# Replacing the second semaphore wait before the variance aggregation in the shared normalisation routine with a small vector-engine write to a scratch column

A Trainium2 kernel in raw Bass, reviewed for correctness before it was run.

## The reference

~~~python
import numpy as np
import jax
import jax.numpy as jnp
def _softmax(x, axis=-1):
    return jax.nn.softmax(x, axis=axis)
def _gelu(x):
    return jax.nn.gelu(x, approximate=True)
def _silu(x):
    return jax.nn.silu(x)
def _sigmoid(x):
    return jax.nn.sigmoid(x)
def _layernorm(x, axis=-1, eps=1e-05):
    m = jnp.mean(x, axis=axis, keepdims=True)
    v = jnp.var(x, axis=axis, keepdims=True)
    return (x - m) / jnp.sqrt(v + eps)
def _scatter_add(tgt, idx, src, axis=0):
    return tgt.at[idx].add(src)
def _segment_sum(src, seg, n):
    return jax.ops.segment_sum(src, seg, n)
kernel_name = 'mk_xattn_ffn_d2_seqx_r4_aa91db'
def setup_inputs(seed: int=0):
    np.random.seed(seed)
    _w = jnp.asarray
    def _rec_inputs():
        import jax
        import jax.numpy as jnp
        _rk = jax.random.key(seed)
        x = -0.0005207 + 1.001 * jax.random.normal(jax.random.fold_in(_rk, 1), (4, 512, 256), jnp.float32)
        _lenS = 512 - jax.random.randint(jax.random.fold_in(_rk, 7), (4,), 0, max(1, 512 // 4) + 1, jnp.int32)
        _lenS2 = 1024 - jax.random.randint(jax.random.fold_in(_rk, 8), (4,), 0, max(1, 1024 // 4) + 1, jnp.int32)
        _ctx_1024P = jax.random.normal(jax.random.fold_in(_rk, 11), (4, 16, 256), jnp.float32)
        _ctx_1024c = jax.random.dirichlet(jax.random.fold_in(_rk, 511), 0.3 * jnp.ones((16,), jnp.float32), (4, 1024))
        _ctx_1024t = jnp.einsum('bsk,bkd->bsd', _ctx_1024c, _ctx_1024P)
        _ctx_1024t = _ctx_1024t * jax.lax.rsqrt(jnp.mean(jnp.square(_ctx_1024t)) + 1e-12) * 0.953939
        ctx_1024 = -1.52775e-05 + 0.999936 * (_ctx_1024t + 0.3 * jax.random.normal(jax.random.fold_in(_rk, 611), (4, 1024, 256), jnp.float32))
        return (x, ctx_1024)
    x, ctx_1024 = _rec_inputs()
    def _L0_xattn_setup():
        import jax, jax.numpy as jnp
        import numpy as np
        DIM = 256
        HEADS = 16
        DHEAD = 64
        INNER = HEADS * DHEAD
        EPS = 1e-05
        def layer_norm(x, g, b):
            mu = jnp.mean(x, axis=-1, keepdims=True)
            var = jnp.mean(jnp.square(x - mu), axis=-1, keepdims=True)
            return (x - mu) * jax.lax.rsqrt(var + EPS) * g + b
        def apply_rope(x, cos, sin):
            d2 = x.shape[-1] // 2
            x1, x2 = (x[..., :d2], x[..., d2:])
            return jnp.concatenate([x1 * cos - x2 * sin, x2 * cos + x1 * sin], axis=-1)
        key = jax.random.key(seed)
        ks = jax.random.split(key, 10)
        B, N, S = (8, 64, 1024)
        latents = jax.random.normal(ks[0], (B, N, DIM), dtype=jnp.float32)
        context = jax.random.normal(ks[1], (B, S, DIM), dtype=jnp.float32)
        cos = jax.random.uniform(ks[2], (S, DHEAD // 2), dtype=jnp.float32)
        sin = jax.random.uniform(ks[3], (S, DHEAD // 2), dtype=jnp.float32)
        init = lambda k, shp, fan_in: jax.random.normal(k, shp, dtype=jnp.float32) / np.sqrt(fan_in)
        return {'latents': latents, 'context': context, 'cos': cos, 'sin': sin, 'ln_lat_g': jnp.ones((DIM,), jnp.float32), 'ln_lat_b': jnp.zeros((DIM,), jnp.float32), 'ln_ctx_g': jnp.ones((DIM,), jnp.float32), 'ln_ctx_b': jnp.zeros((DIM,), jnp.float32), 'Wq': init(ks[4], (DIM, INNER), DIM), 'Wkv': init(ks[5], (DIM, 2 * INNER), DIM), 'Wo': init(ks[6], (INNER, DIM), INNER), 'bo': jnp.zeros((DIM,), jnp.float32)}
    _L0_xattn_all = _L0_xattn_setup()
    _L0_xattn_in = {k: v for k, v in _L0_xattn_all.items() if k in ('cos', 'sin', 'ln_lat_g', 'ln_lat_b', 'ln_ctx_g', 'ln_ctx_b', 'Wq', 'Wkv', 'Wo', 'bo')}
    del _L0_xattn_all
    def _L0_ffn_setup():
        import jax, jax.numpy as jnp
        import numpy as np
        B, S, D, E = (2, 512, 256, 8)
        key = jax.random.key(seed)
        ks = jax.random.split(key, 5)
        x = jax.random.normal(ks[0], (B, S, D), dtype=jnp.float32)
        router_w = jax.random.normal(ks[1], (E, D), dtype=jnp.float32) * 0.02
        router_b = jnp.zeros((E,), dtype=jnp.float32)
        expert_w = jax.random.normal(ks[2], (E, D, D), dtype=jnp.float32) * 0.02
        expert_b = jnp.zeros((E, D), dtype=jnp.float32)
        return {'x': x, 'router_w': router_w, 'router_b': router_b, 'expert_w': expert_w, 'expert_b': expert_b}
    _L0_ffn_all = _L0_ffn_setup()
    _L0_ffn_in = {k: v for k, v in _L0_ffn_all.items() if k in ('router_w', 'router_b', 'expert_w', 'expert_b')}
    del _L0_ffn_all
    def _L1_xattn_setup():
        import jax, jax.numpy as jnp
        import numpy as np
        B, T, S, D, H, DK = (2, 512, 512, 256, 16, 64)
        key = jax.random.key(seed)
        ks = jax.random.split(key, 11)
        s = 1.0 / np.sqrt(D)
        return {'query': jax.random.normal(ks[0], (B, T, D), jnp.float32), 'value': jax.random.normal(ks[1], (B, S, D), jnp.float32), 'key': jax.random.normal(ks[2], (B, S, D), jnp.float32), 'Wq': jax.random.normal(ks[3], (D, H, DK), jnp.float32) * s, 'bq': jnp.zeros((H, DK), jnp.float32), 'Wk': jax.random.normal(ks[4], (D, H, DK), jnp.float32) * s, 'bk': jnp.zeros((H, DK), jnp.float32), 'Wv': jax.random.normal(ks[5], (D, H, DK), jnp.float32) * s, 'bv': jnp.zeros((H, DK), jnp.float32), 'Wo': jax.random.normal(ks[6], (H, DK, D), jnp.float32) * (1.0 / np.sqrt(H * DK)), 'bo': jnp.zeros((D,), jnp.float32)}
    _L1_xattn_all = _L1_xattn_setup()
    _L1_xattn_in = {k: v for k, v in _L1_xattn_all.items() if k in ('Wq', 'bq', 'Wk', 'bk', 'Wv', 'bv', 'Wo', 'bo')}
    del _L1_xattn_all
    def _L1_ffn_setup():
        import jax, jax.numpy as jnp
        import numpy as np
        B, T, D = (4, 512, 256)
        H, DH, E, SEL = (8, 64, 5, 2)
        def _topk_mask(logits, k):
            _, idx = jax.lax.top_k(logits, k)
            return jnp.sum(jax.nn.one_hot(idx, logits.shape[-1], dtype=logits.dtype), axis=-2)
        key = jax.random.key(seed)
        ks = jax.random.split(key, 7)
        s = 0.02
        x = jax.random.normal(ks[0], (B, T, D), dtype=jnp.float32)
        Wq = jax.random.normal(ks[1], (D, H * DH), dtype=jnp.float32) * s
        Wk = jax.random.normal(ks[2], (D, H * DH), dtype=jnp.float32) * s
        Ws = jax.random.normal(ks[3], (D, H * E), dtype=jnp.float32) * s
        Wd = jax.random.normal(ks[4], (D, H * E), dtype=jnp.float32) * s
        Wv = jax.random.normal(ks[5], (E, D, DH), dtype=jnp.float32) * s
        Wo = jax.random.normal(ks[6], (E, DH, D), dtype=jnp.float32) * s
        return {'x': x, 'Wq': Wq, 'Wk': Wk, 'Ws': Ws, 'Wd': Wd, 'Wv': Wv, 'Wo': Wo}
    _L1_ffn_all = _L1_ffn_setup()
    _L1_ffn_in = {k: v for k, v in _L1_ffn_all.items() if k in ('Wq', 'Wk', 'Ws', 'Wd', 'Wv', 'Wo')}
    del _L1_ffn_all
    return {'x': x, 'ctx_1024': ctx_1024, 'L0_xattn_cos': _L0_xattn_in['cos'], 'L0_xattn_sin': _L0_xattn_in['sin'], 'L0_xattn_ln_lat_g': _L0_xattn_in['ln_lat_g'], 'L0_xattn_ln_lat_b': _L0_xattn_in['ln_lat_b'], 'L0_xattn_ln_ctx_g': _L0_xattn_in['ln_ctx_g'], 'L0_xattn_ln_ctx_b': _L0_xattn_in['ln_ctx_b'], 'L0_xattn_Wq': _L0_xattn_in['Wq'], 'L0_xattn_Wkv': _L0_xattn_in['Wkv'], 'L0_xattn_Wo': _L0_xattn_in['Wo'], 'L0_xattn_bo': _L0_xattn_in['bo'], 'L0_ffn_router_w': _L0_ffn_in['router_w'], 'L0_ffn_router_b': _L0_ffn_in['router_b'], 'L0_ffn_expert_w': _L0_ffn_in['expert_w'], 'L0_ffn_expert_b': _L0_ffn_in['expert_b'], 'L1_xattn_Wq': _L1_xattn_in['Wq'], 'L1_xattn_bq': _L1_xattn_in['bq'], 'L1_xattn_Wk': _L1_xattn_in['Wk'], 'L1_xattn_bk': _L1_xattn_in['bk'], 'L1_xattn_Wv': _L1_xattn_in['Wv'], 'L1_xattn_bv': _L1_xattn_in['bv'], 'L1_xattn_Wo': _L1_xattn_in['Wo'], 'L1_xattn_bo': _L1_xattn_in['bo'], 'L1_ffn_Wq': _L1_ffn_in['Wq'], 'L1_ffn_Wk': _L1_ffn_in['Wk'], 'L1_ffn_Ws': _L1_ffn_in['Ws'], 'L1_ffn_Wd': _L1_ffn_in['Wd'], 'L1_ffn_Wv': _L1_ffn_in['Wv'], 'L1_ffn_Wo': _L1_ffn_in['Wo']}
def reference(x, ctx_1024, L0_xattn_cos, L0_xattn_sin, L0_xattn_ln_lat_g, L0_xattn_ln_lat_b, L0_xattn_ln_ctx_g, L0_xattn_ln_ctx_b, L0_xattn_Wq, L0_xattn_Wkv, L0_xattn_Wo, L0_xattn_bo, L0_ffn_router_w, L0_ffn_router_b, L0_ffn_expert_w, L0_ffn_expert_b, L1_xattn_Wq, L1_xattn_bq, L1_xattn_Wk, L1_xattn_bk, L1_xattn_Wv, L1_xattn_bv, L1_xattn_Wo, L1_xattn_bo, L1_ffn_Wq, L1_ffn_Wk, L1_ffn_Ws, L1_ffn_Wd, L1_ffn_Wv, L1_ffn_Wo):
    import jax
    import jax.numpy as jnp
    def _L0_xattn_ref(latents, context, cos, sin, ln_lat_g, ln_lat_b, ln_ctx_g, ln_ctx_b, Wq, Wkv, Wo, bo):
        import jax, jax.numpy as jnp
        import numpy as np
        DIM = 256
        HEADS = 16
        DHEAD = 64
        INNER = HEADS * DHEAD
        EPS = 1e-05
        def layer_norm(x, g, b):
            mu = jnp.mean(x, axis=-1, keepdims=True)
            var = jnp.mean(jnp.square(x - mu), axis=-1, keepdims=True)
            return (x - mu) * jax.lax.rsqrt(var + EPS) * g + b
        def apply_rope(x, cos, sin):
            d2 = x.shape[-1] // 2
            x1, x2 = (x[..., :d2], x[..., d2:])
            return jnp.concatenate([x1 * cos - x2 * sin, x2 * cos + x1 * sin], axis=-1)
        b, n, _ = latents.shape
        s = context.shape[1]
        lat = layer_norm(latents, ln_lat_g, ln_lat_b)
        ctx = layer_norm(context, ln_ctx_g, ln_ctx_b)
        q = (lat @ Wq).reshape(b, n, HEADS, DHEAD).transpose(0, 2, 1, 3)
        kv = ctx @ Wkv
        k, v = jnp.split(kv, 2, axis=-1)
        k = k.reshape(b, s, HEADS, DHEAD).transpose(0, 2, 1, 3)
        v = v.reshape(b, s, HEADS, DHEAD).transpose(0, 2, 1, 3)
        k = apply_rope(k, cos[None, None], sin[None, None])
        scale = DHEAD ** (-0.5)
        attn = jnp.einsum('bhnd,bhsd->bhns', q, k) * scale
        attn = jnp.clip(attn, -11.0, 11.0)
        attn = jax.nn.softmax(attn, axis=-1)
        out = jnp.einsum('bhns,bhsd->bhnd', attn, v)
        out = out.transpose(0, 2, 1, 3).reshape(b, n, INNER)
        return out @ Wo + bo
    def _L0_ffn_ref(x, router_w, router_b, expert_w, expert_b):
        import jax, jax.numpy as jnp
        import numpy as np
        B, S, D, E = (2, 512, 256, 8)
        logits = jnp.einsum('bsd,ed->bse', x, router_w) + router_b
        probs = jax.nn.softmax(logits, axis=-1)
        weights = jnp.max(probs, axis=-1)
        top1 = jnp.argmax(probs, axis=-1)
        y_all = jnp.einsum('bsd,eod->bseo', x, expert_w) + expert_b
        y = jnp.take_along_axis(y_all, top1[:, :, None, None], axis=2)[:, :, 0, :]
        out = y * weights[:, :, None]
        return out
    def _L1_xattn_ref(query, value, key, Wq, bq, Wk, bk, Wv, bv, Wo, bo):
        import jax, jax.numpy as jnp
        import numpy as np
        B, T, S, D, H, DK = (2, 512, 512, 256, 16, 64)
        q = jnp.einsum('btd,dhk->bthk', query, Wq) + bq
        k = jnp.einsum('bsd,dhk->bshk', key, Wk) + bk
        v = jnp.einsum('bsd,dhk->bshk', value, Wv) + bv
        q = q * (1.0 / np.sqrt(DK)).astype(np.float32)
        scores = jnp.einsum('bshk,bthk->bhts', k, q)
        probs = jax.nn.softmax(scores, axis=-1)
        attn = jnp.einsum('bhts,bshk->bthk', probs, v)
        out = jnp.einsum('bthk,hkd->btd', attn, Wo) + bo
        return out
    def _L1_ffn_ref(x, Wq, Wk, Ws, Wd, Wv, Wo):
        import jax, jax.numpy as jnp
        import numpy as np
        B, T, D = (4, 512, 256)
        H, DH, E, SEL = (8, 64, 5, 2)
        def _topk_mask(logits, k):
            _, idx = jax.lax.top_k(logits, k)
            return jnp.sum(jax.nn.one_hot(idx, logits.shape[-1], dtype=logits.dtype), axis=-2)
        e, d, dh = Wv.shape
        h = Wq.shape[1] // dh
        b, t, _ = x.shape
        scale = dh ** (-0.5)
        q = (x @ Wq).reshape(b, t, h, dh).transpose(0, 2, 1, 3)
        k = (x @ Wk).reshape(b, t, h, dh).transpose(0, 2, 1, 3)
        gl_v = (x @ Ws).reshape(b, t, h, e)
        wv = _topk_mask(gl_v, SEL) * jax.nn.sigmoid(gl_v)
        xv = jnp.einsum('btd,edk->btek', x, Wv)
        v = jnp.einsum('bthe,btek->bhtk', wv, xv)
        scores = jnp.einsum('bhid,bhjd->bhij', q * scale, k)
        probs = jax.nn.softmax(scores, axis=-1)
        attn = jnp.einsum('bhij,bhjd->bihd', probs, v)
        gl_o = (x @ Wd).reshape(b, t, h, e)
        mask_o = _topk_mask(gl_o, SEL)
        out = jnp.einsum('bthe,bthk,ekd->btd', mask_o, attn, Wo)
        return out
    x = x + _L0_xattn_ref(_layernorm(x, axis=-1), ctx_1024, L0_xattn_cos, L0_xattn_sin, L0_xattn_ln_lat_g, L0_xattn_ln_lat_b, L0_xattn_ln_ctx_g, L0_xattn_ln_ctx_b, L0_xattn_Wq, L0_xattn_Wkv, L0_xattn_Wo, L0_xattn_bo)
    x = x + _L0_ffn_ref(_layernorm(x, axis=-1), L0_ffn_router_w, L0_ffn_router_b, L0_ffn_expert_w, L0_ffn_expert_b)
    x = x + _L1_xattn_ref(_layernorm(x, axis=-1), ctx_1024, ctx_1024, L1_xattn_Wq, L1_xattn_bq, L1_xattn_Wk, L1_xattn_bk, L1_xattn_Wv, L1_xattn_bv, L1_xattn_Wo, L1_xattn_bo)
    x = x + _L1_ffn_ref(_layernorm(x, axis=-1), L1_ffn_Wq, L1_ffn_Wk, L1_ffn_Ws, L1_ffn_Wd, L1_ffn_Wv, L1_ffn_Wo)
    return x
_drawn_inputs = setup_inputs
def setup_inputs(seed=0):
    import zlib
    import numpy as np
    out = dict(_drawn_inputs(seed))
    spreads = {'L0_xattn_ln_lat_g': (1.0, 0.6),
     'L0_xattn_ln_lat_b': (0.0, 0.54),
     'L0_xattn_ln_ctx_g': (1.0, 0.2),
     'L0_xattn_ln_ctx_b': (0.0, 0.1),
     'L0_xattn_bo': (0.0, 0.1),
     'L0_ffn_router_b': (0.0, 0.282),
     'L0_ffn_expert_b': (0.0, 0.453),
     'L1_xattn_bq': (0.0, 0.425),
     'L1_xattn_bk': (0.0, 0.8),
     'L1_xattn_bv': (0.0, 0.1),
     'L1_xattn_bo': (0.0, 0.1)}
    factors = {'L0_xattn_cos': 5.07, 'L0_xattn_sin': 5.224, 'L1_ffn_Wq': 8.0, 'L1_ffn_Wk': 8.0}
    for name, (base, spread) in spreads.items():
        noise = np.random.default_rng([zlib.crc32(name.encode()), seed]).standard_normal(out[name].shape)
        drawn = base * np.exp(spread * noise) if base else spread * noise
        out[name] = jnp.asarray(drawn.astype(out[name].dtype))
    for name, factor in factors.items():
        out[name] = (out[name] * factor).astype(out[name].dtype)
    return out
~~~

## The kernel before

This version passed the check below.

Parts that the change does not touch are left out, as marked.

~~~python
from contextlib import ExitStack, contextmanager
from math import exp
import concourse.bass as bass
from concourse import mybir
P = 128
D = 256
NQ = 512
QT = NQ // P
DH = 64
EPS = 1e-5
CLIP = 11.0
SCALE = DH ** -0.5
EXPERTS = 5
ROUTED = 8
AHEAD = 2
class Count:
    def __init__(self):
        self.turns, self.here = 0, 0
    @property
    def value(self):
        return self.turns + self.here
class Place:
    UNITS = ("turn", "gate", "kv", "k", "kT", "q", "max", "shift", "sum", "back", "mixT", "out")
    KINDS = UNITS + ("norm_x", "norm_c", "split", "top", "biases")
# ... lines 25 to 33 left out
    @property
    def ring(self):
        return self.units.here % 2
    def passed(self, item):
        kind = item[0]
        if kind in self.UNITS:
            self.bank[self.ring].here += 1
            self.units.here += 1
        if kind == "end":
            self.attends.here += 1
        elif kind in self.n:
            self.n[kind].here += 1
        if kind == "max" and item[4]:
            self.n["top"].here += 1
    def mark(self):
        return [bank.value for bank in self.bank]
@contextmanager
def turns(eng, trips, place, plans):
    dry = Place()
    for plan in plans:
        for item in plan:
            dry.passed(item)
    gain = [count.here for count in dry.counts()]
    assert gain[0] % 2 == 0, "a turn leaves the ring's banks in step"
    was = [(count.turns, count.here) for count in place.counts()]
    with eng.Fori(0, trips) as i:
        for count, k in zip(place.counts(), gain):
            if k:
                count.turns = count.turns + i * k
        yield i
        for count, k, (_, here) in zip(place.counts(), gain, was):
            assert count.here == here + k
    for count, k, (turned, here) in zip(place.counts(), gain, was):
        count.turns, count.here = turned, here + trips * k
def attend_order(NC):
    order = []
    for c in range(NC):
        order.append([("S", 0, c)] + ([("soft", 1, c - 1)] if c else []))
        order.append([("S", 1, c), ("soft", 0, c)])
        if c:
            order += [[("AV", c - 1, 0)], [("AV", c - 1, 1)]]
    order.append([("soft", 1, NC - 1)])
    return order + [[("AV", NC - 1, 0)], [("AV", NC - 1, 1), ("end",)]]
def prepare_order(kind, KT):
    if kind == "self":
        units = [("vslice",), ("k",), ("q",)]
    else:
        units = [("kv", t) for t in range(KT // 2)] + [("q",)] + [("kT", i) for i in range(KT // 4)]
    if kind == "latent":
        return units
    if kind == "cross":
        units = [("biases",)] + units
    halves = KT // 4
    maxima = [[("max", h, qt, i, (qt, i) == (QT - 1, halves - 1)) for qt in range(QT) for i in range(halves)]
              for h in range(2)]
    mid = len(maxima[1]) // 2
    return units + maxima[0] + maxima[1][:mid] + [("shift", 0)] + maxima[1][mid:] + [("shift", 1)]
def step_plan(kind, KT, attend, prepare, finish, split=False):
    first = [("split",)] if split else []
    finishing = [("sum",)] + ([("back",)] if kind == "self" else []) if finish else []
    preparing = prepare_order(kind, KT) if prepare else []
    if not attend:
        return first + finishing + preparing
    if not preparing:
        preparing = [(), ()] + [()] * 12
    between = preparing[:2] + finishing[:1] + preparing[2:4] + finishing[1:] + preparing[4:]
    order = attend_order(KT // 2)
    plan, given = first, 0
    for i, items in enumerate(order):
        until = (i + 1) * len(between) // len(order)
        plan = plan + items + [item for item in between[given:until] if item]
        given = until
    return plan
def normalise(nc, dve, tiles, sems, src, dst, n, base, rounds):
    ALU = mybir.AluOpType
    stats, mv, varr, rstd, newton = tiles
    norm_steps, var_ready, rsqrt_ready = sems
    for t in range(n):
        nc.vector.bn_stats(stats[:, t, :], src(t)).then_inc(norm_steps, 1)
    dve.wait_ge(norm_steps, base + n)
    dve.wait_ge(norm_steps, n)
    for t in range(n):
        nc.vector.bn_aggr(mv[:, t, :], stats[:, t, :]).then_inc(norm_steps, 1)
    dve.wait_ge(norm_steps, base + 2 * n)
    nc.vector.tensor_scalar(varr[:, 0:n], mv[:, 0:n, 1], EPS, None, ALU.add).then_inc(var_ready, 1)
    dve.wait_ge(rsqrt_ready, rounds + 1)
    nc.vector.tensor_tensor(newton[0][:, 0:n], rstd[:, 0:n], rstd[:, 0:n], ALU.mult).then_inc(norm_steps, 1)
    dve.wait_ge(norm_steps, base + (2 * n + 1))
    nc.vector.tensor_tensor(newton[1][:, 0:n], newton[0][:, 0:n], varr[:, 0:n], ALU.mult).then_inc(norm_steps, 1)
    dve.wait_ge(norm_steps, base + (2 * n + 2))
    nc.vector.tensor_scalar(newton[2][:, 0:n], newton[1][:, 0:n], -0.5, 1.5, ALU.mult, ALU.add).then_inc(norm_steps, 1)
    dve.wait_ge(norm_steps, base + (2 * n + 3))
    nc.vector.tensor_tensor(newton[3][:, 0:n], newton[2][:, 0:n], rstd[:, 0:n], ALU.mult).then_inc(norm_steps, 1)
    dve.wait_ge(norm_steps, base + (2 * n + 4))
    for t in range(n):
        nc.vector.tensor_scalar(dst[:, t, :], src(t), mv[:, t, 0:1], newton[3][:, t:t + 1], ALU.subtract, ALU.mult)\
          .then_inc(norm_steps, 1)
def rank_experts(nc, stepped, logits, rank, over, count):
    ALU = mybir.AluOpType
    stepped(nc.vector.memset(rank[:, :, :, :], 0.0))
    for j in range(count):
        for lo, hi, op in ((0, j, ALU.is_gt), (j + 1, count, ALU.is_ge)):
            if lo < hi:
                shape = [*logits.shape[:3], hi - lo]
                stepped(nc.vector.tensor_tensor(over[:, :, :, lo:hi], logits[:, :, :, j:j + 1].broadcast_to(shape),
                                                logits[:, :, :, lo:hi], op))
                stepped(nc.vector.tensor_tensor(rank[:, :, :, lo:hi], rank[:, :, :, lo:hi], over[:, :, :, lo:hi], ALU.add))
def attention_layer(nc, name, kind, x_in, x_out, context, weights, B, NP, KT):
    fp32, f32r = mybir.dt.float32, mybir.dt.float32r
    ALU, ACT, AX = mybir.AluOpType, mybir.ActivationFunctionType, mybir.AxisListType
    latent, cross, own = kind == "latent", kind == "cross", kind == "self"
    shifted = not latent
    NC = KT // 2
    KEYS = KT * P
    HALVES = KEYS // 512
    HEADS = 2 * NP
    NW = P * len(weights["slices"])
    NV = EXPERTS * DH
    NGATE = NV + 2 * HEADS * EXPERTS
    ROUNDS = 2 if latent else 1
    MAIN = (slice(0, 64), slice(64, 128))
    AUX = (slice(64, 128), slice(0, 64))
    ctx = ExitStack()
    with ctx:
        def sb(label, shape, dt=fp32):
            return ctx.enter_context(nc.sbuf_tensor(f"{name}_{label}", shape, dt))
        def sem(label):
            return ctx.enter_context(nc.semaphore(f"{name}_{label}"))
        X, XN = sb("X", [P, QT, D]), sb("XN", [P, QT, D])
        XTH, XTL = sb("XTH", [P, 2, NQ], f32r), sb("XTL", [P, 2, NQ], f32r)
        staging = [sb(f"staging{i}", [P, 512]) for i in range(2)]
        WRAW = sb("WRAW", [P, 2, NW])
        WH = [sb(f"WH{i}", [P, 2, NW], f32r) for i in range(2)]
        WL = [sb(f"WL{i}", [P, 2, NW], f32r) for i in range(2)]
        S1 = [sb(f"S1{i}", [P, 2, KEYS], f32r) for i in range(2)]
        S2 = [sb(f"S2{i}", [P, 2, KEYS], f32r) for i in range(2)] if shifted else S1
        Q1 = [sb(f"Q1{i}", [P, 2, NQ], f32r) for i in range(2)]
        Q2 = [sb(f"Q2{i}", [P, 2, NQ], f32r) for i in range(2)]
        probs = [[sb(f"probs{h}{i}", [P, 2, NQ]) for i in range(2)] for h in range(2)]
        acc = [sb(f"acc{h}", [P, 2, NQ]) for h in range(2)]
        folded = [sb(f"folded{h}", [P, NQ]) for h in range(2)]
        recip = sb("recip", [P, NQ])
        ident, ones = sb("ident", [P, P]), sb("ones", [P, DH])
        neghalf, scale = sb("neghalf", [P, KT]), sb("scale", [P, 2])
        stats, mv = sb("stats", [P, KT, 6]), sb("mv", [P, KT, 2])
        varr, rstd = sb("varr", [P, KT]), sb("rstd", [P, KT])
        newton = [sb(f"newton{i}", [P, KT]) for i in range(4)]
        prime, primes = sb("prime", [P, 1]), sb("primes", [P, 16])
        VN = [sb(f"VN{i}", [P, KT, 256 if cross else 128]) for i in range(2)]
        VC = 128 if cross else 0
        if not own:
            C = sb("C", [P, KT, D])
            CTH, CTL = sb("CTH", [P, 2, KEYS], f32r), sb("CTL", [P, 2, KEYS], f32r)
            OT = sb("OT", [P, NP, NQ])
            WO = sb("WO", [P, NP, D])
            bo = sb("bo", [P, D])
        if latent:
            KR = sb("KR", [P, KT, P])
            cos, sin, nsin = (sb(n, [P, KT, 32]) for n in ("cos", "sin", "nsin"))
            rot1s, rot2s = ([sb(f"{n}{i}", [P, 2, P]) for i in range(2)] for n in ("rot1", "rot2"))
            gbx, gbc = sb("gbx", [P, 2, 2]), sb("gbc", [P, 2, 2])
        else:
            O32 = sb("O32", [P, NQ])
            part = sb("part", [P, 2, QT, HALVES])
            top, negtop = sb("top", [P, 2, QT]), sb("negtop", [P, 2, QT])
            diag = [sb(f"diag{h}", [P, QT, P], f32r) for h in range(2)]
            spread = sb("spread", [P, P], f32r)
        if cross:
            bqkv = sb("bqkv", [P, 3, NP])
            pair_bias = [sb(f"pair_bias{i}", [P, 2]) for i in range(2)]
        if own:
            WO = sb("WO", [P, 3, D])
            gates_raw = sb("gates_raw", [P, 2, NGATE])
            gates_hi, gates_lo = sb("gates_hi", [P, 2, NGATE], f32r), sb("gates_lo", [P, 2, NGATE], f32r)
            gated = sb("gated", [P, QT, NGATE])
            rank = sb("rank", [P, QT, 2 * HEADS, EXPERTS])
            over = sb("over", [P, QT, 2 * HEADS, EXPERTS])
            sigm = sb("sigm", [P, QT, HEADS * EXPERTS])
            VALL = sb("VALL", [P, QT, HEADS * DH])
            prods = [sb(f"prod{i}", [P, HEADS, DH]) for i in range(2)]
            natural = sb("natural", [P, QT, HEADS * DH])
            mixed = sb("mixed", [P, QT, 3 * P])
            mixedT = sb("mixedT", [P, 3, NQ])
        scores = [ctx.enter_context(nc.psum_tensor(f"{name}_scores{h}", [P, 2, NQ], fp32)) for h in range(2)]
        outT = [ctx.enter_context(nc.psum_tensor(f"{name}_outT{i}", [P, NQ], fp32)) for i in range(2)]
        ring = [ctx.enter_context(nc.psum_tensor(f"{name}_ring{i}", [P, 512], fp32)) for i in range(2)]
        x_loaded, c_loaded, w_loaded = sem("x_loaded"), sem("c_loaded"), sem("w_loaded")
        const_loaded, const_set, const_made = sem("const_loaded"), sem("const_set"), sem("const_made")
        x_stored = sem("x_stored")
        norm_steps, var_ready, rsqrt_ready = sem("norm_steps"), sem("var_ready"), sem("rsqrt_ready")
        w_scaled, w_high, w_split = sem("w_scaled"), sem("w_high"), sem("w_split")
        full = sem("full")
        free = [sem(f"free{i}") for i in range(2)]
        staged, turn_high, high = sem("staged"), sem("turn_high"), sem("high")
        v_copied, rotated = sem("v_copied"), sem("rotated")
        top_found, negtop_ready, diag_ready = sem("top_found"), sem("negtop_ready"), sem("diag_ready")
        s_full, exp_done, clipped, av_done = sem("s_full"), sem("exp_done"), sem("clipped"), sem("av_done")
        added = [sem(f"added{h}") for h in range(2)]
        fold_done = [sem(f"fold_done{h}") for h in range(2)]
        normed, out_biased, rows_biased = sem("normed"), sem("out_biased"), sem("rows_biased")
        biases_ready = sem("biases_ready")
        gate_exp, gate_steps, v_sliced, mix_steps = sem("gate_exp"), sem("gate_steps"), sem("v_sliced"), sem("mix_steps")
        norm_tiles, norm_sems = (stats, mv, varr, rstd, newton), (norm_steps, var_ready, rsqrt_ready)
        p_ready, p_ahead = (clipped, 0) if latent else (exp_done, AHEAD)
        CONSTANTS = {"latent": 8, "cross": 5, "self": 4 + EXPERTS}[kind]
        MADE = {"latent": 5, "cross": 10, "self": 12}[kind]
        RANK_STEPS = 1 + 4 * (EXPERTS - 1)
        GATE_STEPS = RANK_STEPS + 4 + QT * (2 * EXPERTS - 1)
        MIX_STEPS = 2 * EXPERTS
        head = [("norm_x",)] + ([("norm_c",)] if latent else []) + [("split",), ("split",)]
        head += [("turn", "x", ch, 0) for ch in range(2)]
        if own:
            head += [("gate", t) for t in range(QT)] + [("masks",)]
        else:
            head += [("turn", "c", ch, g) for g in range(KT // 4) for ch in range(2)]
        head += step_plan(kind, KT, False, True, False)
        first_step = step_plan(kind, KT, True, True, False, split=True)
        step = step_plan(kind, KT, True, True, True, split=True)
        late_step = step_plan(kind, KT, True, True, True)
        last_step = step_plan(kind, KT, True, False, True)
        tail = step_plan(kind, KT, False, False, True)
        if own:
            tail += [("mix", t) for t in range(QT)] + [("mixT", t) for t in range(QT)]
        tail += [("out", t) for t in range(QT)]
        def walk(eng, do):
            place = Place()
            with turns(eng, B, place, [head, first_step] + [step] * (NP - 3) + [late_step, last_step, tail]) as b:
                do(place, b, -1, 1, head)
                do(place, b, 0, 0, first_step)
                loops = (NP - 3) // 2
                if loops:
                    with turns(eng, loops, place, [step, step]) as j:
                        do(place, b, 2 * j + 1, 1, step)
                        do(place, b, 2 * j + 2, 0, step)
                for p in range(1 + 2 * loops, NP - 2):
                    do(place, b, p, p % 2, step)
                do(place, b, NP - 2, NP % 2, late_step)
                do(place, b, NP - 1, 1 - NP % 2, last_step)
                do(place, b, NP, NP % 2, tail)
        def evacuated(eng, mark):
            for i in range(2):
                eng.wait_ge(free[i], mark[i] + 1)
        def norm_count(place):
            return place["norm_x"] * (ROUNDS * (3 * QT + 4)) + place["norm_c"] * (3 * KT + 4)
        def norm_rounds(place):
            return place["norm_x"] * ROUNDS + place["norm_c"]
        def add_up(eng, ops, place, h, c):
            steps = (NC - 1) * place.attends.value
            if c >= 1:
                eng.wait_ge(p_ready, place.attends.value * (2 * NC) + (2 * c + h + 1 + p_ahead))
                if c == 1:
                    eng.wait_ge(fold_done[h], place.attends.value + AHEAD)
                else:
                    eng.wait_ge(added[h], steps + (c - 1 + AHEAD))
                first = probs[h][0] if c == 1 else acc[h]
                ops.tensor_tensor(acc[h][:, :, :], first[:, :, :], probs[h][c % 2][:, :, :], ALU.add).then_inc(added[h], 1)
            if c == NC - 1:
                eng.wait_ge(added[h], steps + (NC - 1 + AHEAD))
                eng.wait_ge(normed, place["sum"] + AHEAD)
                ops.tensor_tensor(folded[h][:, :], acc[h][:, 0, :], acc[h][:, 1, :], ALU.add).then_inc(fold_done[h], 1)
        block = ctx.enter_context(nc.Block())
        @block.sync
        def _(sp):
            n_const = [0]
            def constant(dst, src, columns=False):
                sp.dma_start(dst, src, allow_slow_non_contiguous=columns).then_inc(const_loaded, 16)
                n_const[0] += 1
            if own:
                sp.wait_ge(const_set, 1)
                constant(WO[:, 0:2, :], weights["Wo"][0:256, :].rearrange("(c p) n -> p c n", p=P))
                constant(WO[0:64, 2, :], weights["Wo"][256:320, :])
                for e in range(EXPERTS):
                    constant(gates_raw[:, :, e * DH:(e + 1) * DH], weights["Wv"][e].rearrange("(c p) n -> p c n", p=P))
                for i, w in enumerate(("Ws", "Wd")):
                    at = NV + i * HEADS * EXPERTS
                    constant(gates_raw[:, :, at:at + HEADS * EXPERTS], weights[w].rearrange("(c p) n -> p c n", p=P))
            else:
                constant(WO[:, :, :], weights["Wo"].rearrange("(c p) n -> p c n", p=P))
# ... lines 312 to 348 left out
        def _(pool):
            nc.gpsimd.memset(WO[:, 2, :] if own else prime[:, :], 0.0).then_inc(const_set, 1)
            nc.gpsimd.memset(ident[:, :], 0.0).then_inc(const_set, 1)
            pool.wait_ge(const_set, 2)
# ... lines 353 to 375 left out
            for i, (s, k) in enumerate(((free[0], 1), (free[1], 1), (full, AHEAD), (w_split, 1), (exp_done, AHEAD),
                                        (av_done, AHEAD), (added[0], AHEAD), (added[1], AHEAD),
                                        (fold_done[0], AHEAD), (fold_done[1], AHEAD), (normed, AHEAD),
                                        (out_biased, AHEAD), (x_stored, 16))):
                nc.gpsimd.memset(primes[:, i:i + 1], 0.0).then_inc(s, k)
            def do(place, b, p, par, plan):
                splits = 0
                for item in plan:
                    if item[0] in ("norm_x", "norm_c"):
                        n = QT if item[0] == "norm_x" else KT
                        for r in range(ROUNDS if item[0] == "norm_x" else 1):
                            pool.wait_ge(var_ready, norm_rounds(place) + (r + 1))
                            nc.gpsimd.tensor_tensor(rstd[:, 0:n], varr[:, 0:n], neghalf[:, 0:n], ALU.pow)\
                              .then_inc(rsqrt_ready, 1)
                    elif item[0] == "split":
                        i = splits if plan is head else par
# ... lines 392 to 497 left out
        def _(dve):
            dve.wait_ge(const_made, MADE)
            def masks(place, b):
# ... lines 501 to 506 left out
                G = gated[:, :, NV:NGATE].rearrange("p t (g e) -> p t g e", e=EXPERTS)
# ... lines 508 to 514 left out
                for t in range(QT):
                    V = VALL[:, t, :].rearrange("p (h k) -> p h k", h=HEADS)
# ... lines 517 to 524 left out
            def do(place, b, p, par, plan):
                nxt = 1 - par
                for item in plan:
# ... lines 528 to 532 left out
                    if u == "norm_x":
                        dve.wait_ge(x_loaded, 16 * b + 16)
                        normalise(nc, dve, norm_tiles, norm_sems, lambda t: X[:, t, :], XN, QT, norm_count(place), norm_rounds(place))
                        if latent:
                            base = norm_count(place) + (3 * QT + 4)
                            dve.wait_ge(norm_steps, base)
                            normalise(nc, dve, norm_tiles, norm_sems, lambda t: XN[:, t, :], XN, QT, base, norm_rounds(place) + 1)
                    elif u == "norm_c":
                        dve.wait_ge(c_loaded, 16 * b + 16)
                        normalise(nc, dve, norm_tiles, norm_sems, lambda t: C[:, t, :], C, KT, norm_count(place), norm_rounds(place))
                    elif u == "turn":
                        _, src, ch, g = item
                        H, L = (XTH, XTL) if src == "x" else (CTH, CTL)
# ... lines 546 to 554 left out
                    elif u == "kv" and latent:
                        t = item[1]
                        rot1, rot2 = rot1s[place.ring], rot2s[place.ring]
                        tiles = slice(2 * t, 2 * t + 2)
                        K = bank[:, :].rearrange("p (s n) -> p s n", s=2)[:, :, 0:128]
                        K4 = K.rearrange("p s (g i) -> p s g i", i=32)
# ... lines 561 to 564 left out
                        nc.vector.tensor_tensor(rot1[:, :, :].rearrange("p s (g i) -> p s g i", i=32), K4,
                                                cos[:, tiles, :].unsqueeze(2).broadcast_to([P, 2, 4, 32]), ALU.mult)\
                          .then_inc(rotated, 1)
                        for f, table in ((0, nsin), (1, sin)):
                            nc.vector.tensor_tensor(R5[:, :, :, f, :], K5[:, :, :, 1 - f, :],
                                                    table[:, tiles, :].unsqueeze(2).broadcast_to([P, 2, 2, 32]), ALU.mult)\
                              .then_inc(rotated, 1)
                        dve.wait_ge(rotated, 3 * place["kv"] + 3)
                        nc.vector.tensor_tensor(KR[:, tiles, :], rot1[:, :, :], rot2[:, :, :], ALU.add).then_inc(taken, 1)
                    elif u in ("k", "kT"):
                        cols = slice(item[1] * 512, item[1] * 512 + 512) if u == "kT" else slice(0, 512)
# ... lines 576 to 650 left out
        def _(pe):
# ... lines 652 to 658 left out
            def do(place, b, p, par, plan):
# ... lines 660 to 662 left out
                for item in plan:
# ... lines 664 to 667 left out
                    if u == "turn":
                        _, src, ch, g = item
                        if src == "x":
                            pe.wait_ge(norm_steps, norm_count(place))
                        elif cross:
                            pe.wait_ge(c_loaded, 16 * b + 16)
# ... lines 674 to 724 left out
                        pe.wait_ge(exp_done, place.attends.value * (2 * NC) + (2 * c + h - 1 + AHEAD))
                        for k in range(2):
                            ks = slice((2 * c + k) * P, (2 * c + k + 1) * P)
                            last = product(scores[h][:, k, :], [(S1[par][:, h, ks], Q1[par][:, h, :]),
                                                                (S2[par][:, h, ks], Q2[par][:, h, :])])
                        last.then_inc(s_full, 1)
                    elif u == "AV":
                        _, c, k = item
                        if k == 0:
                            pe.wait_ge(p_ready, place.attends.value * (2 * NC) + (2 * c + 2 + p_ahead))
                            if c == 0:
                                pe.wait_ge(normed, place.attends.value + (AHEAD - 1))
                                if own:
                                    pe.wait_ge(v_sliced, place.attends.value + 1)
                        for h in range(2):
                            last = nc.tensor.matmul(outT[par][MAIN[h], :], VN[par][:, 2 * c + k, VC + h * DH:VC + (h + 1) * DH],
                                                    probs[h][c % 2][:, k, :], start=(c == 0 and k == 0),
                                                    stop=(c == NC - 1 and k == 1))
                        if k == 1:
                            last.then_inc(av_done, 1)
                    elif u == "sum":
                        for h in range(2):
                            pe.wait_ge(fold_done[h], place["sum"] + (1 + AHEAD))
                            last = nc.tensor.matmul(bank[MAIN[h], :], ones[:, :], folded[h][:, :], start=True, stop=True)
                        last.then_inc(full, 1)
                    elif u == "back":
                        pe.wait_ge(normed, place["back"] + (1 + AHEAD))
                        for t in range(QT):
                            last = nc.tensor.transpose(bank[:, t * P:(t + 1) * P], O32[:, t * P:(t + 1) * P], ident[:, :])
                        last.then_inc(full, 1)
                    elif u == "mixT":
                        t = item[1]
                        pe.wait_ge(mix_steps, MIX_STEPS * (QT * b + (t + 1)))
                        for c in range(3):
                            last = nc.tensor.transpose(bank[:, c * P:(c + 1) * P], mixed[:, t, c * P:(c + 1) * P], ident[:, :])
                        last.then_inc(full, 1)
                    elif u == "out":
                        t = item[1]
                        ts = slice(t * P, (t + 1) * P)
                        if t == 0:
                            if own:
                                evacuated(pe, place.mark())
                            else:
                                pe.wait_ge(normed if latent else out_biased, place["sum"] + AHEAD)
                        O, chunks = (mixedT, 3) if own else (OT, NP)
                        product(bank[:, 0:D], [(O[:, c, ts], WO[:, c, :]) for c in range(chunks)]).then_inc(full, 1)
                    place.passed(item)
                    if u == "kv":
                        kv_mark = place.mark()
            walk(pe, do)
def expert_layer(nc, name, x_in, x_out, weights, B):
    fp32, f32r = mybir.dt.float32, mybir.dt.float32r
    ALU, ACT, AX = mybir.AluOpType, mybir.ActivationFunctionType, mybir.AxisListType
    E = ROUTED
    WIDE = E * D
    BANKS = 4
    SETUP = 2 * E
    PER_BATCH = QT * E // 2
    ctx = ExitStack()
    with ctx:
        def sb(label, shape, dt=fp32):
            return ctx.enter_context(nc.sbuf_tensor(f"{name}_{label}", shape, dt))
        def sem(label):
            return ctx.enter_context(nc.semaphore(f"{name}_{label}"))
        X, XN = sb("X", [P, QT, D]), sb("XN", [P, QT, D])
        XT = [sb(f"XT{part}", [P, 2, NQ], f32r) for part in ("high", "low")]
        raw = sb("raw", [P, 2 * E, D])
        W = [sb(f"W{part}", [P, 2, WIDE], f32r) for part in ("high", "low")]
        router_raw = sb("router_raw", [P, 2, E])
        router = [sb(f"router_{part}", [P, 2, E], f32r) for part in ("high", "low")]
        router_b = sb("router_b", [P, E])
        bias_raw, bias_high = sb("bias_raw", [64, WIDE]), sb("bias_high", [64, WIDE], f32r)
        bias, ones = sb("bias", [P, WIDE], f32r), sb("ones", [P, P], f32r)
        ident, neghalf = sb("ident", [P, P]), sb("neghalf", [P, QT])
        tiles = (sb("stats", [P, QT, 6]), sb("mv", [P, QT, 2]), sb("varr", [P, QT]), sb("rstd", [P, QT]),
                 [sb(f"newton{i}", [P, QT]) for i in range(4)])
        varr, rstd = tiles[2], tiles[3]
        logits, less = sb("logits", [P, QT, 1, E]), sb("less", [P, QT, E])
        rank, over = sb("rank", [P, QT, 1, E]), sb("over", [P, QT, 1, E])
        top, total, weight = sb("top", [P, QT]), sb("total", [P, QT]), sb("weight", [P, QT])
        pick = sb("pick", [P, QT, E])
        turned = [ctx.enter_context(nc.psum_tensor(f"{name}_turned{i}", [P, NQ], fp32)) for i in range(2)]
        routed = ctx.enter_context(nc.psum_tensor(f"{name}_routed", [P, QT, E], fp32))
        ring = [ctx.enter_context(nc.psum_tensor(f"{name}_ring{i}", [P, 512], fp32)) for i in range(BANKS)]
        const_loaded, const_made, router_split = sem("const_loaded"), sem("const_made"), sem("router_split")
        bias_steps = sem("bias_steps")
        x_loaded, x_stored = sem("x_loaded"), sem("x_stored")
        norm_steps, var_ready, rsqrt_ready = sem("norm_steps"), sem("var_ready"), sem("rsqrt_ready")
        w_full, w_high = sem("w_full"), sem("w_high")
        free = [sem(f"free{i}") for i in range(BANKS)]
        turn_full, turn_high, turn_done = sem("turn_full"), sem("turn_high"), sem("turn_done")
        route_full, route_steps, exp_done = sem("route_full"), sem("route_steps"), sem("exp_done")
        full, first_added = sem("full"), sem("first_added")
        ROUTE_STEPS = 3 + (4 * (E - 1) + 1) + 4
        NORM_STEPS = 3 * QT + 4
        block = ctx.enter_context(nc.Block())
        @block.sync
        def _(sp):
            sp.dma_start(raw[:, :, :], weights["L0_ffn_expert_w"].rearrange("e (c p) d -> p (e c) d", p=P))\
              .then_inc(const_loaded, 16)
            sp.dma_start(router_b[:, :], weights["L0_ffn_router_b"].rearrange("(a n) -> a n", a=1).broadcast_to([P, E]))\
              .then_inc(const_loaded, 16)
            for c in range(2):
                sp.dma_start(router_raw[:, c, :], weights["L0_ffn_router_w"][:, c * P:(c + 1) * P].rearrange("e p -> p e"),
                             allow_slow_non_contiguous=True).then_inc(const_loaded, 16)
            for row in (0, 32):
                sp.dma_start(bias_raw[row:row + 1, :], weights["L0_ffn_expert_b"].rearrange("(a e) d -> a (e d)", a=1))\
                  .then_inc(const_loaded, 16)
            sp.wait_ge(const_made, 1)
            with sp.Fori(0, B) as b:
                sp.wait_ge(x_stored, 16 * b + 16)
                sp.dma_start(X[:, :, :], x_in[bass.ds(b * NQ, NQ), :].rearrange("(t p) d -> p t d", p=P)).then_inc(x_loaded, 16)
                for i in range(BANKS):
                    sp.wait_ge(free[i], (SETUP + PER_BATCH) // BANKS + (PER_BATCH // BANKS) * b)
                sp.dma_start(x_out[bass.ds(b * NQ, NQ), :].rearrange("(t p) d -> p t d", p=P), X[:, :, :]).then_inc(x_stored, 16)
            sp.wait_ge(x_stored, 16 * B + 16)
        @block.gpsimd
        def _(pool):
            nc.gpsimd.memset(ident[:, :], 0.0).then_inc(const_made, 1)
            nc.gpsimd.memset(bias[:, :].bitcast(fp32), 0.0).then_inc(const_made, 1)
            nc.gpsimd.memset(ones[:, :].bitcast(fp32), 1.0).then_inc(const_made, 1)
            nc.gpsimd.memset(neghalf[:, :], -0.5).then_inc(x_stored, 16)
            pool.wait_ge(const_made, 3)
            nc.gpsimd.affine_select(out=ident[:, :], in_=ident[:, :], compare_op=ALU.not_equal, fill=1.0, base=0,
                                    pattern=[[-1, P]], channel_multiplier=1).then_inc(const_made, 1)
            pool.wait_ge(const_made, 4)
            pool.wait_ge(x_stored, 16)
            with pool.Fori(0, B) as b:
                pool.wait_ge(var_ready, b + 1)
                nc.gpsimd.tensor_tensor(rstd[:, :], varr[:, :], neghalf[:, :], ALU.pow).then_inc(rsqrt_ready, 1)
        @block.scalar
        def _(act):
            for u in range(SETUP):
                ch, pair = u % 2, u // 2
                act.wait_ge(w_full, u + 1)
                nc.scalar.activation(W[0][:, ch, pair * 256:pair * 256 + 256], ring[u % BANKS][:, 0:256], ACT.Copy)\
                  .then_inc(w_high, 1)
            with act.Fori(0, B) as b:
                for ch in range(2):
                    act.wait_ge(turn_full, 2 * b + (ch + 1))
                    nc.scalar.activation(XT[0][:, ch, :], turned[ch][:, :], ACT.Copy).then_inc(turn_high, 1)
                act.wait_ge(route_steps, ROUTE_STEPS * b + 3)
                nc.scalar.activation(less[:, :, :], less[:, :, :], ACT.Exp).then_inc(exp_done, 1)
        @block.vector
        def _(dve):
            dve.wait_ge(const_made, 4)
            dve.wait_ge(const_loaded, 96)
            nc.vector.tensor_copy(router[0][:, :, :], router_raw[:, :, :]).then_inc(router_split, 1)
            dve.wait_ge(router_split, 1)
            nc.vector.tensor_tensor(router[1][:, :, :], router_raw[:, :, :], router[0][:, :, :].bitcast(fp32), ALU.subtract)\
              .then_inc(router_split, 1)
# ... lines 876 to 886 left out
            with dve.Fori(0, B) as b:
                dve.wait_ge(x_loaded, 16 * b + 16)
                normalise(nc, dve, tiles, (norm_steps, var_ready, rsqrt_ready), lambda t: X[:, t, :], XN, QT,
                          NORM_STEPS * b, b)
                for ch in range(2):
# ... lines 892 to 929 left out
        def _(pe):
# ... lines 931 to 942 left out
            with pe.Fori(0, B) as b:
                pe.wait_ge(norm_steps, NORM_STEPS * b + NORM_STEPS)
                for ch in range(2):
                    for t in range(QT):
# ... lines 947 to 977 left out
def build(nc, ins, out):
    B, S, _ = ins["x"].shape
    assert S == NQ
    KEYS = ins["ctx_1024"].shape[1]
    between = [nc.dram_tensor(f"x_after_{i}", (B * S, D), mybir.dt.float32).ap() for i in range(3)]
# ... lines 983 to 988 left out
_INS = ["x", "ctx_1024", "L0_xattn_cos", "L0_xattn_sin", "L0_xattn_ln_lat_g", "L0_xattn_ln_lat_b", "L0_xattn_ln_ctx_g",
# ... lines 990 to 993 left out
def kernel(**inputs):
# ... lines 995 to 1000 left out
    for name in _INS:
        a = _np.ascontiguousarray(inputs[name])
        arrays[f"in_{name}_dram"] = a
        ins[name] = nc.dram_tensor(f"in_{name}_dram", a.shape, _mybir.dt.from_np(a.dtype), kind="ExternalInput").ap()
    shape = inputs["x"].shape
    out = nc.dram_tensor("out_0_dram", shape, _mybir.dt.float32, kind="ExternalOutput").ap()
# ... lines 1007 to 1010 left out
~~~

## The change

The layer-norm helper waits on `norm_steps` for its `bn_stats` results before `bn_aggr` reads them, and it used to issue a second wait on the same semaphore with a smaller count. This version drops that second wait. In its place it puts a one-column `memset` of a scratch tile named `carrier`, so that a plain vector instruction stands between the loop-dependent wait and the first `bn_aggr`. The scratch column is allocated in the attention layers and in the expert layer and passed along with the other normalisation tiles.

~~~diff
--- before.py
+++ after.py
@@ -105,14 +105,14 @@
         given = until
     return plan
 def normalise(nc, dve, tiles, sems, src, dst, n, base, rounds):
     ALU = mybir.AluOpType
-    stats, mv, varr, rstd, newton = tiles
+    stats, mv, varr, rstd, newton, carrier = tiles
     norm_steps, var_ready, rsqrt_ready = sems
     for t in range(n):
         nc.vector.bn_stats(stats[:, t, :], src(t)).then_inc(norm_steps, 1)
     dve.wait_ge(norm_steps, base + n)
-    dve.wait_ge(norm_steps, n)
+    nc.vector.memset(carrier[:, :], 0.0)
     for t in range(n):
         nc.vector.bn_aggr(mv[:, t, :], stats[:, t, :]).then_inc(norm_steps, 1)
     dve.wait_ge(norm_steps, base + 2 * n)
     nc.vector.tensor_scalar(varr[:, 0:n], mv[:, 0:n, 1], EPS, None, ALU.add).then_inc(var_ready, 1)
@@ -177,9 +177,9 @@
         neghalf, scale = sb("neghalf", [P, KT]), sb("scale", [P, 2])
         stats, mv = sb("stats", [P, KT, 6]), sb("mv", [P, KT, 2])
         varr, rstd = sb("varr", [P, KT]), sb("rstd", [P, KT])
         newton = [sb(f"newton{i}", [P, KT]) for i in range(4)]
-        prime, primes = sb("prime", [P, 1]), sb("primes", [P, 16])
+        prime, carrier, primes = sb("prime", [P, 1]), sb("carrier", [P, 1]), sb("primes", [P, 16])
         VN = [sb(f"VN{i}", [P, KT, 256 if cross else 128]) for i in range(2)]
         VC = 128 if cross else 0
         if not own:
             C = sb("C", [P, KT, D])
@@ -232,9 +232,9 @@
         fold_done = [sem(f"fold_done{h}") for h in range(2)]
         normed, out_biased, rows_biased = sem("normed"), sem("out_biased"), sem("rows_biased")
         biases_ready = sem("biases_ready")
         gate_exp, gate_steps, v_sliced, mix_steps = sem("gate_exp"), sem("gate_steps"), sem("v_sliced"), sem("mix_steps")
-        norm_tiles, norm_sems = (stats, mv, varr, rstd, newton), (norm_steps, var_ready, rsqrt_ready)
+        norm_tiles, norm_sems = (stats, mv, varr, rstd, newton, carrier), (norm_steps, var_ready, rsqrt_ready)
         p_ready, p_ahead = (clipped, 0) if latent else (exp_done, AHEAD)
         CONSTANTS = {"latent": 8, "cross": 5, "self": 4 + EXPERTS}[kind]
         MADE = {"latent": 5, "cross": 10, "self": 12}[kind]
         RANK_STEPS = 1 + 4 * (EXPERTS - 1)
@@ -796,9 +796,9 @@
         bias_raw, bias_high = sb("bias_raw", [64, WIDE]), sb("bias_high", [64, WIDE], f32r)
         bias, ones = sb("bias", [P, WIDE], f32r), sb("ones", [P, P], f32r)
         ident, neghalf = sb("ident", [P, P]), sb("neghalf", [P, QT])
         tiles = (sb("stats", [P, QT, 6]), sb("mv", [P, QT, 2]), sb("varr", [P, QT]), sb("rstd", [P, QT]),
-                 [sb(f"newton{i}", [P, QT]) for i in range(4)])
+                 [sb(f"newton{i}", [P, QT]) for i in range(4)], sb("carrier", [P, 1]))
         varr, rstd = tiles[2], tiles[3]
         logits, less = sb("logits", [P, QT, 1, E]), sb("less", [P, QT, E])
         rank, over = sb("rank", [P, QT, 1, E]), sb("over", [P, QT, 1, E])
         top, total, weight = sb("top", [P, QT]), sb("total", [P, QT]), sb("weight", [P, QT])
~~~

## The check

The check is the build for the chip, then a run in the instruction-level simulator with its race detector on. The run must end, and the outputs must be finite and agree with the reference within bounds. The ways it can end:

A. it passes
B. a data race: two accesses to the same memory (SBUF, PSUM or DRAM) that nothing orders, a PSUM bank conflict among them
C. a semaphore race: a wait that different increments can meet, or an increment or clear that is not ordered with a wait and can change what the wait sees
D. deadlock or hang: instructions wait on each other for ever, whether the build finds the cycle, the simulator stops, or the run times out
E. NaN or inf turns up in an output or on the way
F. wrong values: finite, but they differ from the reference by more than the check allows
G. a read of memory that was never written or still holds another tile's data, or an access out of bounds
H. the build refuses the kernel: no space, an operand or instruction that the hardware rules do not allow, or a check of the builder such as low-precision accumulation
I. the chip stops the program with an error

## The review, before the run

**The removed wait.** `dve.wait_ge(norm_steps, n)` stood directly after `dve.wait_ge(norm_steps, base + n)`. `base` is never negative and nothing visible lowers the semaphore, so the first wait implies the second. In the expert layer `base` is `NORM_STEPS * b`, that is 0, 16, 32, 48 with `n` = 4. The first wait is for 4, 20, 36, 52, while the second was always for 4. Dropping it loses no ordering.

**`bn_stats` to `bn_aggr`.** The remaining wait now comes before the `memset`, and the `bn_aggr` loop follows on the same queue. If the wait is carried by the `memset`, the in-order vector queue still holds every `bn_aggr` behind it. The old code relied on the same property, because one wait covered all `n` aggregations and one later wait covers all `n` final `tensor_scalar` calls.

**Counts.** The `memset` has no `then_inc`, so the arithmetic is unchanged: `n` + `n` + 4 + `n` = 3n + 4 increments per call. This matches `3 * QT + 4`, `3 * KT + 4` and `NORM_STEPS`. Had it incremented `norm_steps`, every later `base` would have drifted. `var_ready` and `rsqrt_ready` still step once per round. No deadlock and no new semaphore ambiguity appear.

**`carrier`: writers and readers.** Only the vector engine writes it and nobody reads it, so there is no uninitialised read and no numeric effect. The one conflict is write after write between successive calls: two rounds for the latent `norm_x`, then `norm_c`, then the next trip of the batch loop.

The earlier `memset` signals nothing itself. However, 2n + 4 later vector instructions of that call increment `norm_steps`, alongside the separate `var_ready` step. The next `memset` stands behind `base' + n`, where `base'` already includes all of them. In the latent layer with `n` = 4, the first `memset` follows the wait for 4 and the second follows the wait for 20. Count 20 is unreachable until the whole first round of 16 has signalled.

An increment on a later instruction therefore vouches for the earlier `memset`, provided the detector takes an engine's completions as ordered. The Trainium skill's page on PSUM describes the ScalarE, VectorE and GpSimdE queues as strict FIFO. The passing code already leans on this for the tensor engine: `last.then_inc(s_full, 1)` also vouches for earlier matmuls that have no increment.

The visible vector instructions all carry their own increment, and `primes` uses a separate column per `memset`. The analogy is therefore not proof for this engine. **This is the place that deserves the least trust.**

**Layer boundaries.** `carrier` returns to the allocator with its layer's other tensors. Its last write precedes `norm_steps` increments that the tensor engine waits for, and much later vector work. It is no worse ordered at the block's end than `stats` or `mv`.

**Space.** The cross layer is the largest. X, XN, XTH and XTL take 16 KiB, S1 and S2 32 KiB, probs 16 KiB, VN 16 KiB, C, CTH and CTL 24 KiB, and OT 16 KiB. With the rest the total is about 190,500 bytes per partition if it uses three weight slices. The Trainium skill's SBUF page gives about 208 KiB usable. Four more bytes, even padded, fit. `prime` was already a one-column fp32 tile, so later tensors keep 4-byte alignment.

**Python plumbing.** Both tuples gained a sixth element, matching the new unpacking. `tiles[2]` and `tiles[3]` in the expert layer still name `varr` and `rstd`. The name is prefixed per layer.

**Build.** A vector `memset` of fp32 into SBUF is ordinary, and `rank_experts` already issues one. A loop-dependent wait in front of a plain vector instruction also occurs already, for instance before `tensor_scalar` at `base + 2 * n`. A refusal specific to this combination is possible but unsupported by anything shown.

**Two-input hazards.** The `memset` has no tensor input, so the rule about SBUF inputs in different quadrants does not apply.

Chances: A 0.78, B 0.12, C 0.02, D 0.01, E 0.005, F 0.01, G 0.005, H 0.04, I 0.01.

Forecast: A.

## The result

The version passed the check.

## Which parts matter

Each of these was run through the same check:

- the change without its part at lines 109 to 109 (from `stats, mv, varr, rstd, newton = tiles`) of the kernel before: was refused by the build ("ValueError: too many values to unpack (expected 5) /   line 649, in _: walk(dve, do) /   line 261, in walk: do(place, b, -1, 1, head)")
- the change without its part at lines 114 to 114 (from `dve.wait_ge(norm_steps, n)`) of the kernel before: passed the check
- the change without its part at lines 236 to 236 (from `norm_tiles, norm_sems = (stats, mv, varr, rstd, newton), (norm_steps, `) of the kernel before: was refused by the build ("ValueError: not enough values to unpack (expected 6, got 5) /   line 649, in _: walk(dve, do) /   line 261, in walk: do(place, b, -1, 1, head)")

## Why

The removed wait asked for nothing that the remaining one does not. `dve.wait_ge(norm_steps, base + n)` stands before it, and `base` is never negative. In the expert layer `base` is `NORM_STEPS * b` with 16 steps per trip. The remaining wait is therefore for 4, 20, 36 and 52 over four trips, while the removed one was for 4 every time. The passing version and the run that keeps the old line both agree with this.

**`stats` into `mv`.** The `n` `bn_stats` calls each increment `norm_steps`. The wait for `base + n` comes after them, then the `memset`, then the `bn_aggr` loop, all in one vector program. The `memset` does not release anything, and no `bn_aggr` can come before the wait in that program. Putting the `bn_aggr` loop ahead of the wait would have let it read `stats` without a completed count (not run).

**Counts.** The `memset` carries no `then_inc`, so a call still gives n + n + 4 + n increments, which is the `3 * QT + 4` and `3 * KT + 4` that `norm_count` assumes. An increment of `norm_steps` on the `memset` would have made it 3n + 5. Then `base + 2 * n` could be met with one `bn_aggr` outstanding. The tensor engine's wait for `NORM_STEPS * b + NORM_STEPS` could be met before the last normalised tile was done (not run).

**`carrier` written again and again.** Only the vector engine writes it, and nothing reads it. In the latent layer one trip makes three calls. With `QT` = 4 and `KT` = 8 (1024 keys in tiles of 128) they give 16, 16 and 28 increments. The waits in front of the `memset` are for 4, 20 and 40 on the first trip, and for 64 at the first call of the next. Each of these includes every increment of the calls before. Of each earlier call's increments, all but the n from `bn_stats` belong to instructions that follow that call's `memset` in program order. The detector reported nothing here. Whether it accepts the pair for the later increments, or simply because both writes are on one engine, the runs do not tell.

**Plumbing.** The unpacking and the tuples must change together. Leaving the old unpacking gave "too many values to unpack (expected 5)". Leaving the old `norm_tiles` gave "not enough values to unpack (expected 6, got 5)". The expert layer passes its own tuple to the same function, so a five-element tuple there would meet the same unpacking (not run). The build accepted the extra `[P, 1]` tile, so space is settled.

**What stays open.** The run that leaves out the edit at the wait restores the old line and removes the `memset`. It passed with `carrier` allocated but unused. So each of the two forms passes the check. Neither run has a `bn_aggr` directly behind the loop-dependent wait, with no second wait and no `memset` between. Whether that form builds and passes is not run, so the runs do not show that anything is needed at that place.

## On a chip

The pass does not measure whether the `memset` costs time, nor does it show the chip's ordering of the `bn_stats` to `bn_aggr` hand-over. The Trainium skill's page "VectorE: DVE Perf Modes" says a same-engine read after write without a semaphore can read stale data on trn2. Here the code keeps the wait for the full `base + n` ahead of the reads, and the rewritten `carrier` is never read.

## The review in hindsight

The forecast of A was right. The deciding step was the comparison of the two waits with numbers: "The first wait is for 4, 20, 36, 52, while the second was always for 4." The check that the `memset` adds no increment closed the count question, and the tuple check matches the two refused builds.

The largest doubt, the unsignalled write of `carrier`, was worked through with the counts 4 and 20 and left as the least trusted place. The run reported no race there.

One gap is real though harmless to the forecast. The review judged the `memset` behind the loop-dependent wait, and it found the removed wait without value for ordering. It did not ask whether `bn_aggr` could stand directly behind that loop-dependent wait. The code before had a second wait between them and the code after has a `memset`, so the form with neither is untested.

## What to carry to other kernels

When a wait is removed, compare its value on every trip with a wait that remains on the same semaphore, on the same engine and ahead of the same guarded instructions; if the remaining one is never smaller and the count never falls, the removed wait added no ordering. Whether the build needs something at that place is a separate question. When an instruction is added to a counted sequence, check first whether it increments the counted semaphore, then where its output is written next and which count stands before that write. When a shared helper's tuple grows, every caller must change with it, since a partial change here was refused at build. A passing replacement does not show that the replacement was needed; that takes a run with neither form.
